# A change to a kernel

A Trainium2 kernel in raw Bass. Each change is traced through the code before it is run; then its result is given, and at the end why.

## The inputs

From the reference program:

~~~python
kernel_name = 'mk_xattn_ffn_d1_seqx_r4_76f07a'
~~~

The reference program's inputs, by name, type and shape:

~~~text
x: float32 [4, 1024, 256]
ctx_1024: float32 [4, 77, 256]
L0_xattn_Wq: float32 [256, 256]
L0_xattn_bq: float32 [256]
L0_xattn_Wk: float32 [256, 16]
L0_xattn_bk: float32 [16]
L0_xattn_Wv: float32 [256, 16]
L0_xattn_bv: float32 [16]
L0_xattn_Wo: float32 [256, 256]
L0_xattn_bo: float32 [256]
L0_ffn_W1: float32 [256, 1024]
L0_ffn_b1: float32 [1024]
L0_ffn_W2: float32 [1024, 256]
L0_ffn_b2: float32 [256]
~~~

## The kernel

This version passes the check below. Parts that the changes do not touch are left out, as marked.

~~~python
import concourse.bass as bass
from concourse import mybir
from contextlib import ExitStack
F32 = mybir.dt.float32
F32R = mybir.dt.float32r
ALU = mybir.AluOpType
ACT = mybir.ActivationFunctionType
AX = mybir.AxisListType
P = 128
NB, SEQ, D = 4, 1024, 256
KEYS = 77
HEADS, DH = 16, 16
FF = 1024
BLK = 512
NT = BLK // P
NBLK = NB * SEQ // BLK
BLK_PER_B = SEQ // BLK
KC = D // P
FC = FF // P
HH = P // DH
HALVES = HEADS // HH
GH = HH // 2
SROW = HH * KEYS
GROUPS = HEADS // GH
GD = GH * DH
GROW = GH * KEYS
PC = -(-SROW // P)
PW = PC * P
PAIRS = 3
UNITS = HALVES * NT
# ... lines 31 to 36 stand in the diff
    out_blk = out.rearrange("b (c t p) d -> (b c) p t d", t=NT, p=P)
    stack = ExitStack()
    def sb(name, shape, dt=F32):
        return stack.enter_context(nc.sbuf_tensor(name, shape, dt))
    def sem(name):
        return stack.enter_context(nc.semaphore(name))
    def f(ap):
        return ap.bitcast(F32)
    with stack:
        ident = sb("ident", [P, P])
        wq = sb("wq", [P, 2, KC, D], F32R)
        wo = sb("wo", [P, 2, KC, D], F32R)
        w1 = sb("w1", [P, 2, KC, FF], F32R)
        w2 = sb("w2", [P, 2, FC, D], F32R)
        bq_sb = sb("bq_sb", [GD, GROUPS])
        b1_sb = sb("b1_sb", [P, FC])
        bk_sb = sb("bk_sb", [P, 1])
        bo_bc = sb("bo_bc", [P, D])
# ... lines 55 to 60 stand in the diff
        k_mask = sb("k_mask", [P, GH])
        v_mask = sb("v_mask", [P, 2, PAIRS, GH])
        k_cur = sb("k_cur", [P, 2, GH, KEYS], F32R)
        v_cur = sb("v_cur", [P, 2, PAIRS, 2, P], F32R)
        x_sb = sb("x_sb", [P, NT, D])
        xb = sb("xb", [P, NT, D])
        xn = sb("xn", [P, NT, D])
        xnT = sb("xnT", [P, 2, KC, BLK], F32R)
        qT = sb("qT", [P, GROUPS, BLK], F32R)
        s_sub = sb("s_sub", [P, 2, PW])
        e_f = sb("e_f", [P, 2, PW])
        pT = sb("pT", [P, 2, HALVES, PC, BLK], F32R)
        att = sb("att", [P, HALVES, BLK])
        attT = sb("attT", [P, 2, HALVES, BLK], F32R)
        smax = sb("smax", [P, 2, HH])
        x2 = sb("x2", [P, NT, D])
        x2b = sb("x2b", [P, NT, D])
        xn2 = sb("xn2", [P, NT, D])
        x2nT = sb("x2nT", [P, 2, KC, BLK], F32R)
        h_f = sb("h_f", [P, 2, BLK])
        st = [sb(f"st{n}", [P, NT, 6]) for n in (1, 2)]
        mv = [sb(f"mv{n}", [P, NT, 2]) for n in (1, 2)]
        nmean = [sb(f"nmean{n}", [P, NT]) for n in (1, 2)]
        lnv = [sb(f"lnv{n}", [P, NT]) for n in (1, 2)]
        rstd = [sb(f"rstd{n}", [P, NT]) for n in (1, 2)]
        y2 = [sb(f"y2_{n}", [P, NT]) for n in (1, 2)]
# ... lines 87 to 92 stand in the diff
            w1_raw = tmp("w1_raw", [P, KC, FF])
            w2_raw = tmp("w2_raw", [P, FC, D])
            wo_raw = tmp("wo_raw", [P, KC, D])
            wq_raw = tmp("wq_raw", [P, KC, D])
            ctx_sb = tmp("ctx_sb", [KEYS, NB, D])
            ctxT = tmp("ctxT", [P, KC, NB * KEYS])
            wk_raw = tmp("wk_raw", [P, KC, DH])
            wk_rep = tmp("wk_rep", [P, KC, HH, DH])
            wv_sb = tmp("wv_sb", [P, KC, DH])
            v_f = tmp("v_f", [KEYS, NB, DH])
            v_all = tmp("v_all", [KEYS, 2, NB, DH])
        hT = sb("hT", [P, 2, FC, BLK], F32R)
        sel = x2b[0:KEYS, :, :].rearrange("k t d -> k (t d)")[:, 0:PW]
        s_ps = stack.enter_context(nc.psum_tensor("s_ps", [P, 4, 512], F32))
        t_ps = stack.enter_context(nc.psum_tensor("t_ps", [P, 2, 512], F32))
        g_ps = stack.enter_context(nc.psum_tensor("g_ps", [P, 2, 512], F32))
        t_flat = t_ps[:, :, :].rearrange("p a b -> p (a b)")
        kv_loaded, wk_loaded = sem("kv_loaded"), sem("wk_loaded")
        kv_bias_loaded, bias_loaded, ffn_bias_loaded = sem("kv_bias_loaded"), sem("bias_loaded"), sem("ffn_bias_loaded")
        wq_loaded, wo_loaded = sem("wq_loaded"), sem("wo_loaded")
# ... lines 113 to 119 stand in the diff
        lnv_done = [sem(f"lnv{n}_done") for n in (1, 2)]
        rstd_done = [sem(f"rstd{n}_done") for n in (1, 2)]
        refined = [sem(f"refined{n}") for n in (1, 2)]
        xn_done, xn2_done = sem("xn_done"), sem("xn2_done")
        xb_done, x2b_done = sem("xb_done"), sem("x2b_done")
        xnT_ps, xnT_hi, xnT_lo = sem("xnT_ps"), sem("xnT_hi"), sem("xnT_lo")
# ... lines 126 to 137 stand in the diff
                      w1[:, LO, c, h * 512:(h + 1) * 512], w1_loaded) for c in range(KC) for h in range(2)]
        w2_pieces = [(w2_raw[:, c:c + 2, :], w2[:, HI, c:c + 2, :], w2[:, LO, c:c + 2, :], w2_loaded)
                     for c in range(0, FC, 2)]
        pieces = w1_pieces + w2_pieces
        assert len(pieces) == UNITS
# ... lines 143 to 148 stand in the diff
            eng.dma_start(wq_raw[:, :, :], Wq.rearrange("(c p) n -> p c n", p=P)).then_inc(wq_loaded, 16)
            for h in range(HH):
                eng.dma_start(bk_sb[h * DH:(h + 1) * DH, :], bk.rearrange("(d a) -> d a", a=1)).then_inc(kv_bias_loaded, 16)
            eng.dma_start(bv_bc[:, :], bv.partition_broadcast(KEYS)).then_inc(kv_bias_loaded, 16)
            eng.dma_start(bq_sb[:, :], bq.rearrange("(g p) -> p g", p=GD), allow_slow_non_contiguous=True).then_inc(bias_loaded, 16)
            eng.dma_start(bo_bc[:, :], bo.partition_broadcast(P)).then_inc(bias_loaded, 16)
            eng.dma_start(wo_raw[:, :, :], Wo.rearrange("(c p) n -> p c n", p=P)).then_inc(wo_loaded, 16)
            eng.dma_start(w1_raw[:, :, :], W1.rearrange("(c p) n -> p c n", p=P)).then_inc(w1_loaded, 16)
            eng.dma_start(w2_raw[:, :, :], W2.rearrange("(c p) n -> p c n", p=P)).then_inc(w2_loaded, 16)
            eng.dma_start(b1_sb[:, :], b1.rearrange("(m p) -> p m", p=P), allow_slow_non_contiguous=True).then_inc(ffn_bias_loaded, 16)
            eng.dma_start(b2_bc[:, :], b2.partition_broadcast(P)).then_inc(ffn_bias_loaded, 16)
            def load_next(i):
                eng.wait_ge(xb_done, i + 1)
                eng.dma_start(x_sb[:, :, :], x_blk[i + 1]).then_inc(x_loaded, 16)
            def store(i):
                for tp in range(2):
                    eng.wait_ge(out_done, 2 * i + tp + 1)
                    eng.dma_start(out_blk[i][:, 2 * tp:2 * tp + 2, :],
                                  x2b[:, 2 * tp:2 * tp + 2, :]).then_inc(out_stored, 16)
            load_next(0)
            load_next(1)
            store(0)
            with eng.Fori(2, NBLK - 1) as i:
# ... lines 172 to 179 stand in the diff
                n = len(steps) * len(PASSES)
                j = 0
                for s in steps:
                    for a, b in PASSES:
# ... lines 184 to 195 stand in the diff
                        lambda b, c: xnT[:, b, c, :], range(KC)).then_inc(q_ps, 1)
            def scores(u):
                hf, t = divmod(u, NT)
                for j in range(2):
                    for a in (HI, LO):
                        last = nc.tensor.matmul(s_ps[:, 2 * (u % 2) + j, 0:GROW],
                                                qT[:, 2 * hf + j, t * P:(t + 1) * P],
                                                k_cur[:, a, :, :].rearrange("p h k -> p (h k)"),
                                                start=(a == HI), stop=(a == LO))
                last.then_inc(score_ps, 1)
# ... lines 206 to 226 stand in the diff
                    eng.wait_ge(sub_done, 8 * i + k + 1)
                    if k >= 1:
                        eng.wait_ge(e_done, 8 * i + k)
                    for c in range(PC):
                        last = nc.tensor.transpose(t_flat[:, c * P:(c + 1) * P],
                                                   s_sub[:, k % 2, c * P:(c + 1) * P], ident[:, :])
                    last.then_inc(subT_ps, 1)
                    if k + 2 < UNITS:
                        scores(k + 2)
                eng.wait_ge(v_ready, i + 1)
# ... lines 237 to 251 stand in the diff
                    eng.wait_ge(xnT_lo, 2 * (i + 2))
                eng.wait_ge(att_lo, 2 * (i + 1))
                for tp in range(2):
                    for t in (2 * tp, 2 * tp + 1):
                        last = mm3(t_ps[:, tp, (t % 2) * D:(t % 2 + 1) * D],
                                   lambda a, c: attT[:, a, c, t * P:(t + 1) * P],
                                   lambda b, c: wo[:, b, c, :], range(KC))
                    last.then_inc(o_ps, 1)
# ... lines 260 to 282 stand in the diff
            last.then_inc(setup_pe, 1)
            for b in range(NB):
                for c in range(KC):
                    last = nc.tensor.matmul(s_ps[0:KEYS, 3, b * DH:(b + 1) * DH],
# ... lines 287 to 298 stand in the diff
                                        sel[:, c * P:(c + 1) * P],
                                        v_all[:, :, :, :].rearrange("k a b d -> k (a b d)"),
                                        start=True, stop=True)
            last.then_inc(setup_pe, 1)
            eng.wait_ge(q_lo, GROUPS)
            eng.wait_ge(k_ready, 1)
# ... lines 305 to 321 stand in the diff
            eng.dma_start(wk_raw[:, :, :], Wk.rearrange("(c p) n -> p c n", p=P)).then_inc(wk_loaded, 16)
            eng.dma_start(wv_sb[:, :, :], Wv.rearrange("(c p) n -> p c n", p=P)).then_inc(wk_loaded, 16)
            eng.preload_act_table_set("natural_log_exp_and_others")
            def inv_std(n, i):
                eng.wait_ge(nmean_done[n], i + 1)
                nc.scalar.activation(lnv[n][:, :], mv[n][:, :, 1], ACT.Ln, bias=eps_sb[:, :]).then_inc(lnv_done[n], 1)
                eng.wait_ge(lnv_done[n], i + 1)
                nc.scalar.activation(rstd[n][:, :], lnv[n][:, :], ACT.Exp, scale=-0.5).then_inc(rstd_done[n], 1)
            def rows_high(dst, ps_done, done, i):
                for c in range(KC):
                    eng.wait_ge(ps_done, 2 * i + c + 1)
                    nc.scalar.activation(dst[:, HI, c, :], t_ps[:, c, :], ACT.Copy).then_inc(done, 1)
            def query_high(i, m):
                eng.wait_ge(q_ps, 2 * i + m + 1)
                for j in range(2):
                    nc.scalar.activation(qT[0:GD, 2 * m + j, :], s_ps[j * GD:(j + 1) * GD, m, :], ACT.Identity,
# ... lines 338 to 345 stand in the diff
                                     bias=b1_sb[:, k:k + 1]).then_inc(hf_done, 1)
            def step(i, ffn, more):
                for k in range(UNITS):
                    if ffn:
                        hidden(i - 1, k)
                    hf, t = divmod(k, NT)
                    eng.wait_ge(subT_ps, 8 * i + k + 1)
                    src = t_flat[:, 0:PW].rearrange("p (c t) -> p c t", t=P)
# ... lines 354 to 360 stand in the diff
                        raw, high, _, loaded = pieces[k]
                        eng.wait_ge(loaded, 16)
                        nc.scalar.activation(high, raw, ACT.Copy).then_inc(w_hi, 1)
                if more:
                    inv_std(0, i + 1)
                for g in range(4):
                    num, den = group_part(g)
                    hf = g // 2
                    eng.wait_ge(pv_ps, 4 * i + g + 1)
                    nc.scalar.activation(att[num, hf, :], s_ps[den, g, :], ACT.Ln).then_inc(log_done, 1)
                    eng.wait_ge(log_done, 4 * i + g + 1)
                    nc.scalar.activation(att[num, hf, :], att[num, hf, :], ACT.Exp, scale=-1.0).then_inc(inv_done, 1)
                    if g == 2:
                        att_high(i, 0)
                if more:
                    rows_high(xnT, xnT_ps, xnT_hi, i + 1)
                att_high(i, 1)
                if more:
                    query_high(i + 1, 0)
                    inv_std(1, i)
                    query_high(i + 1, 1)
                else:
                    inv_std(1, i)
                rows_high(x2nT, x2nT_ps, x2nT_hi, i)
            def att_high(i, hf):
                eng.wait_ge(att_done, 4 * i + 2 * hf + 2)
# ... lines 387 to 393 stand in the diff
            nc.scalar.activation(k_rep[:, HI, :].bitcast(F32R), s_ps[:, 2, 0:NB * KEYS], ACT.Identity,
                                 bias=bk_sb[:, :]).then_inc(setup_act, 1)
            eng.wait_ge(wq_loaded, 16)
            nc.scalar.activation(wq[:, HI, :, :], wq_raw[:, :, :], ACT.Copy).then_inc(w_hi, 1)
            rows_high(xnT, xnT_ps, xnT_hi, 0)
            eng.wait_ge(wo_loaded, 16)
            nc.scalar.activation(wo[:, HI, :, :], wo_raw[:, :, :], ACT.Copy).then_inc(w_hi, 1)
# ... lines 401 to 403 left out
            step(0, False, True)
            eng.wait_ge(ffn_bias_loaded, 32)
            step(1, True, True)
            with eng.Fori(2, NBLK - 1) as i:
                step(i, True, True)
            step(NBLK - 1, True, False)
            for k in range(FC):
                hidden(NBLK - 1, k)
        @block.vector
        def _(eng):
            def stats(n, src, i, tiles):
                for t in tiles:
                    nc.vector.bn_stats(st[n][:, t, :], src[:, t, :]).then_inc(stats_done[n], 1)
            def moments(n, i):
                for t in range(NT):
                    nc.vector.bn_aggr(mv[n][:, t, :], st[n][:, t, :]).then_inc(aggr_done[n], 1)
                eng.wait_ge(aggr_done[n], 4 * (i + 1))
                nc.vector.tensor_scalar(nmean[n][:, :], mv[n][:, :, 0], -1.0, None, ALU.mult).then_inc(nmean_done[n], 1)
            def normed(n, dst, src, done, i):
                eng.wait_ge(rstd_done[n], i + 1)
                nc.vector.tensor_tensor(y2[n][:, :], rstd[n][:, :], rstd[n][:, :], ALU.mult).then_inc(refined[n], 1)
                eng.wait_ge(refined[n], 4 * i + 1)
                nc.vector.scalar_tensor_tensor(vy2[n][:, :], mv[n][:, :, 1], EPS, y2[n][:, :],
                                               ALU.add, ALU.mult).then_inc(refined[n], 1)
                eng.wait_ge(refined[n], 4 * i + 2)
                nc.vector.tensor_scalar(corr[n][:, :], vy2[n][:, :], -0.5, 1.5, ALU.mult, ALU.add).then_inc(refined[n], 1)
                eng.wait_ge(refined[n], 4 * i + 3)
                nc.vector.tensor_tensor(istd[n][:, :], rstd[n][:, :], corr[n][:, :], ALU.mult).then_inc(refined[n], 1)
                eng.wait_ge(refined[n], 4 * i + 4)
                for t in range(NT):
                    nc.vector.tensor_scalar(dst[:, t, :], src[:, t, :], nmean[n][:, t:t + 1],
                                            istd[n][:, t:t + 1], ALU.add, ALU.mult).then_inc(done, 1)
            def rows_low(dst, high_done, done, i):
                for c in range(KC):
                    eng.wait_ge(high_done, 2 * i + c + 1)
                    nc.vector.tensor_tensor(dst[:, LO, c, :], t_ps[:, c, :], f(dst[:, HI, c, :]),
                                            ALU.subtract).then_inc(done, 1)
            def query_low(i, m):
                for j in range(2):
                    g = 2 * m + j
                    eng.wait_ge(q_hi, GROUPS * i + g + 1)
                    nc.vector.scalar_tensor_tensor(qT[GD:P, g, :], s_ps[j * GD:(j + 1) * GD, m, :],
# ... lines 446 to 451 stand in the diff
                                        e_f[:, k % 2, :].rearrange("p (c t) -> p c t", t=P),
                                        f(pT[:, HI, hf, :, t * P:(t + 1) * P]), ALU.subtract).then_inc(p_lo, 1)
            def att_low(i, hf):
# ... lines 455 to 476 stand in the diff
                        eng.wait_ge(subT_ps, 8 * i + k - 1)
                    eng.wait_ge(max_done, 8 * i + k + 1)
# ... lines 479 to 496 stand in the diff
                    num, _ = group_part(g)
                    eng.wait_ge(inv_done, 4 * i + g + 1)
                    nc.vector.tensor_tensor(att[num, g // 2, :], s_ps[num, g, :], att[num, g // 2, :],
                                            ALU.mult).then_inc(att_done, 1)
                    if g == 2:
                        att_low(i, 0)
                if more:
# ... lines 504 to 534 stand in the diff
            moments(0, 0)
            normed(0, xn, x_sb, xn_done, 0)
            eng.wait_ge(kv_bias_loaded, 16 * (HH + 1))
# ... lines 538 to 546 stand in the diff
            nc.vector.scalar_tensor_tensor(k_rep[:, LO, :].bitcast(F32R), s_ps[:, 2, 0:NB * KEYS], bk_sb[:, :],
                                           k_rep[:, HI, :], ALU.add, ALU.subtract).then_inc(setup_dve, 1)
            eng.wait_ge(w_hi, 1)
            nc.vector.tensor_tensor(wq[:, LO, :, :], wq_raw[:, :, :], f(wq[:, HI, :, :]),
                                    ALU.subtract).then_inc(w_lo, 1)
            rows_low(xnT, xnT_hi, xnT_lo, 0)
            eng.wait_ge(w_hi, 2)
            nc.vector.tensor_tensor(wo[:, LO, :, :], wo_raw[:, :, :], f(wo[:, HI, :, :]),
                                    ALU.subtract).then_inc(w_lo, 1)
            eng.wait_ge(bias_loaded, 32)
            query_low(0, 0)
            query_low(0, 1)
            eng.wait_ge(setup_pe, 4)
            nc.vector.tensor_copy(v_rows[:, 0:4, :, :, :].rearrange("p c a b d -> p (c a b d)"),
# ... lines 561 to 573 stand in the diff
                return nc.gpsimd.tensor_tensor(dst[:, :, :], src[:, :, :],
                                               row[:, :].unsqueeze(1).broadcast_to([P, NT, D]), ALU.add)
            def keys(i):
                b = i // BLK_PER_B
                for a in (HI, LO):
                    last = nc.gpsimd.tensor_tensor(
                        k_cur[:, a, :, :], k_rep[:, a, bass.ds(b * KEYS, KEYS)].unsqueeze(1).broadcast_to([P, GH, KEYS]),
                        k_mask[:, :].unsqueeze(2).broadcast_to([P, GH, KEYS]), ALU.mult)
                last.then_inc(k_ready, 1)
            def values(i):
                b = i // BLK_PER_B
                for gg in range(2):
                    num, _ = group_part(gg)
                    for a in (HI, LO):
                        last = nc.gpsimd.tensor_tensor(
                            v_cur[:, gg, :, a, num].rearrange("p j (h d) -> p j h d", d=DH),
                            v_rows[:, 2 * gg:2 * gg + PAIRS, a, bass.ds(b, 1), :].broadcast_to([P, PAIRS, GH, DH]),
                            v_mask[:, gg, :, :].unsqueeze(3).broadcast_to([P, PAIRS, GH, DH]), ALU.mult)
# ... lines 592 to 609 stand in the diff
                    eng.wait_ge(pv_ps, 4 * (i + 1))
                    values(i + 1)
# ... lines 612 to 617 stand in the diff
                                    base=0, pattern=[[-1, P]], channel_multiplier=1).then_inc(setup_pool, 1)
            nc.gpsimd.memset(sel[:, SROW:PW], 0.0)
# ... lines 620 to 625 stand in the diff
            nc.gpsimd.affine_select(out=p_mask[:, :], in_=p_mask[:, :], compare_op=ALU.is_ge, fill=0.0,
                                    base=0, pattern=[[-DH, HH]], channel_multiplier=1).then_inc(setup_pool, 1)
            row = [[2 * P - GROW, 2], [P, PAIRS], [-KEYS, GH]]
            nc.gpsimd.affine_select(out=v_mask[:, :, :, :], in_=v_mask[:, :, :, :], compare_op=ALU.is_ge, fill=0.0,
                                    base=0, pattern=row, channel_multiplier=1).then_inc(setup_pool, 1)
            eng.wait_ge(setup_pool, 6)
            nc.gpsimd.affine_select(out=p_mask[:, :], in_=p_mask[:, :], compare_op=ALU.is_ge, fill=0.0,
                                    base=DH - 1, pattern=[[DH, HH]], channel_multiplier=-1).then_inc(setup_pool, 1)
# ... lines 634 to 637 left out
            nc.gpsimd.tensor_tensor(k_mask[:, :], p_mask[:, 0:GH], p_mask[:, GH:HH], ALU.add).then_inc(setup_pool, 1)
            for gg in range(2):
                _, den = group_part(gg)
                for a in (HI, LO):
                    dst = v_cur[:, gg, :, a, den].rearrange("p j (h d) -> p j h d", d=DH)
# ... lines 643 to 654 stand in the diff
            step(1, True, True, False)
# ... lines 656 to 665 stand in the diff
    import numpy as _np
    import concourse.bacc as _bacc
    from concourse import mybir as _mybir
    from concourse.bass_utils import run_bass_kernel_spmd as _run
    nc = _bacc.Bacc("TRN2", target_bir_lowering=False, num_devices=1)
# ... lines 671 to 675 left out
    out = nc.dram_tensor("out_dram", (NB, SEQ, D), F32, kind="ExternalOutput").ap()
# ... lines 677 to 679 left out
~~~

## The check

Each version is built for the chip and then run in the instruction-level simulator with its race detector on. The run must end, and the outputs must be finite and agree with the reference within bounds. A version can fail by a data race, a semaphore race, a deadlock, NaN or inf, wrong values, a read of memory that it has not written, or a refusal by the build. The simulator fills memory that was never written with NaN and refuses most reads of bytes that still belong to an earlier tile.

## Change 1, to the kernel above

~~~diff
--- before.py
+++ after.py
@@ -31,6 +31,10 @@
 SCALE = float(DH) ** -0.5
 EPS = 1e-5
 HI, LO = 0, 1
+POOL_UNITS = (1, 3, 5)
+STAT_UNITS = (1, 3, 5, 6)
+POOL_HIDDEN = (3, 6)
+WARM = (9, 5, 6)
 PASSES = ((HI, HI), (LO, HI), (HI, LO))
 def xattn_ffn(nc, x, ctx, Wq, bq, Wk, bk, Wv, bv, Wo, bo, W1, b1, W2, b2, out):
     x_blk = x.rearrange("b (c t p) d -> (b c) p t d", t=NT, p=P)
@@ -55,6 +59,7 @@
         b2_bc = sb("b2_bc", [P, D])
         bv_bc = sb("bv_bc", [KEYS, DH])
         eps_sb = sb("eps_sb", [P, 1])
+        zero_sb = sb("zero_sb", [P, 1])
         k_rep = sb("k_rep", [P, 2, NB * KEYS])
         v_rows = sb("v_rows", [P, PC, 2, NB, DH])
         p_mask = sb("p_mask", [P, HH])
@@ -87,6 +92,7 @@
         vy2 = [sb(f"vy2_{n}", [P, NT]) for n in (1, 2)]
         corr = [sb(f"corr{n}", [P, NT]) for n in (1, 2)]
         istd = [sb(f"istd{n}", [P, NT]) for n in (1, 2)]
+        count2 = sb("count2", [P, NT])
         with ExitStack() as early:
             def tmp(name, shape):
                 return early.enter_context(nc.sbuf_tensor(name, shape, F32))
@@ -113,7 +119,8 @@
         w1_loaded, w2_loaded = sem("w1_loaded"), sem("w2_loaded")
         x_loaded, out_stored = sem("x_loaded"), sem("out_stored")
         setup_pool, setup_dve, setup_act, setup_pe = (sem(f"setup_{e}") for e in ("pool", "dve", "act", "pe"))
-        w_hi, w_lo = sem("w_hi"), sem("w_lo")
+        wk_repeated = sem("wk_repeated")
+        w_hi, w_lo, w_lo_pool = sem("w_hi"), sem("w_lo"), sem("w_lo_pool")
         stats_done = [sem(f"stats{n}_done") for n in (1, 2)]
         aggr_done = [sem(f"aggr{n}_done") for n in (1, 2)]
         nmean_done = [sem(f"nmean{n}_done") for n in (1, 2)]
@@ -126,12 +133,14 @@
         q_ps, q_hi, q_lo = sem("q_ps"), sem("q_hi"), sem("q_lo")
         k_ready, v_ready = sem("k_ready"), sem("v_ready")
         score_ps, max_done, sub_done = sem("score_ps"), sem("max_done"), sem("sub_done")
-        subT_ps, p_hi, e_done, p_lo = sem("subT_ps"), sem("p_hi"), sem("e_done"), sem("p_lo")
+        subT_ps, p_hi, e_done = sem("subT_ps"), sem("p_hi"), sem("e_done")
+        p_lo, p_lo_pool = sem("p_lo"), sem("p_lo_pool")
         pv_ps, log_done, inv_done, att_done = sem("pv_ps"), sem("log_done"), sem("inv_done"), sem("att_done")
         att_hi, att_lo = sem("att_hi"), sem("att_lo")
         o_ps, x2_done = sem("o_ps"), sem("x2_done")
         x2nT_ps, x2nT_hi, x2nT_lo = sem("x2nT_ps"), sem("x2nT_hi"), sem("x2nT_lo")
         h_ps, h_hi, hf_done, h_lo = sem("h_ps"), sem("h_hi"), sem("hf_done"), sem("h_lo")
+        h_hi_pool = sem("h_hi_pool")
         y_ps, out_done = sem("y_ps"), sem("out_done")
         block = stack.enter_context(nc.Block())
         w1_pieces = [(w1_raw[:, c, h * 512:(h + 1) * 512], w1[:, HI, c, h * 512:(h + 1) * 512],
@@ -143,6 +152,11 @@
         def group_part(g):
             a = (g % 2) * 64
             return slice(a, a + 64), slice(64 - a, 128 - a)
+        def prob_low_done(i, k):
+            before = [u for u in POOL_UNITS if u < k]
+            if k in POOL_UNITS:
+                return p_lo_pool, len(POOL_UNITS) * i + len(before) + 1
+            return p_lo, (UNITS - len(POOL_UNITS)) * i + k - len(before) + 1
         @block.sync
         def _(eng):
             eng.dma_start(x_sb[:, :, :], x_blk[0]).then_inc(x_loaded, 16)
@@ -172,8 +186,10 @@
                 load_next(i)
                 store(i - 1)
             store(NBLK - 2)
-            store(NBLK - 1)
-            eng.wait_ge(out_stored, 32 * NBLK)
+            for t in range(NT):
+                eng.wait_ge(out_done, 2 * (NBLK - 1) + t + 1)
+                eng.dma_start(out_blk[NBLK - 1][:, t, :], x2b[:, t, :]).then_inc(out_stored, 16)
+            eng.wait_ge(out_stored, 32 * (NBLK - 1) + 16 * NT)
         @block.tensor
         def _(eng):
             def mm3(o, lhs, rhs, steps):
@@ -184,12 +200,14 @@
                         last = nc.tensor.matmul(o, lhs(a, s), rhs(b, s), start=(j == 0), stop=(j == n - 1))
                         j += 1
                 return last
-            def transpose_rows(src, done):
-                for c in range(KC):
-                    for t in range(NT):
-                        last = nc.tensor.transpose(t_ps[:, c, t * P:(t + 1) * P],
-                                                   src[:, t, c * P:(c + 1) * P], ident[:, :])
-                    last.then_inc(done, 1)
+            def transpose_rows(src, src_done, done, i):
+                for t in range(NT):
+                    eng.wait_ge(src_done, 4 * i + t + 1)
+                    for c in range(KC):
+                        tr = nc.tensor.transpose(t_ps[:, c, t * P:(t + 1) * P],
+                                                 src[:, t, c * P:(c + 1) * P], ident[:, :])
+                        if t == NT - 1:
+                            tr.then_inc(done, 1)
             def queries():
                 for m in range(KC):
                     mm3(s_ps[:, m, :], lambda a, c: wq[:, a, c, m * P:(m + 1) * P],
@@ -206,21 +224,24 @@
             def ffn_in(k):
                 mm3(g_ps[:, k % 2, :], lambda a, c: w1[:, a, c, k * P:(k + 1) * P],
                     lambda b, c: x2nT[:, b, c, :], range(KC)).then_inc(h_ps, 1)
-            def ffn_out(tp, ps=g_ps, waits=None):
-                def hidden_rows(a, k, t):
-                    if waits is not None and t == 2 * tp and a == HI:
+            def ffn_out(t, out=None, waits=None):
+                def hidden_rows(a, k):
+                    if waits is not None and a == HI:
                         eng.wait_ge(h_lo, waits + k + 1)
                     return hT[:, a, k, t * P:(t + 1) * P]
-                for t in (2 * tp, 2 * tp + 1):
-                    last = mm3(ps[:, tp, (t % 2) * D:(t % 2 + 1) * D],
-                               lambda a, k: hidden_rows(a, k, t),
-                               lambda b, k: w2[:, b, k, :], range(FC))
-                last.then_inc(y_ps, 1)
-            def step(i, ffn, more):
+                if out is None:
+                    out = g_ps[:, t // 2, (t % 2) * D:(t % 2 + 1) * D]
+                mm3(out, hidden_rows,
+                    lambda b, k: w2[:, b, k, :], range(FC)).then_inc(y_ps, 1)
+            def step(i, ffn, more, ffn_before=True):
                 if ffn:
                     eng.wait_ge(x2nT_lo, 2 * i)
+                    if not ffn_before:
+                        eng.wait_ge(w_lo_pool, len(pieces))
                 for k in range(UNITS):
                     if ffn:
+                        if k == 1 and ffn_before:
+                            eng.wait_ge(out_done, 2 * (i - 1))
                         if k >= 2:
                             eng.wait_ge(hf_done, 8 * (i - 1) + k - 1)
                         ffn_in(k)
@@ -237,15 +258,17 @@
                 for g in range(4):
                     hf, gg = divmod(g, 2)
                     if gg == 0:
-                        eng.wait_ge(p_lo, 8 * i + NT * (hf + 1))
+                        for last_unit in (max(u for u in range(NT * (hf + 1)) if (u in POOL_UNITS) == pool)
+                                          for pool in (False, True)):
+                            eng.wait_ge(*prob_low_done(i, last_unit))
                     mm3(s_ps[:, g, :], lambda a, j: v_cur[:, gg, j, a, :],
                         lambda b, j: pT[:, b, hf, 2 * gg + j, :], range(PAIRS)).then_inc(pv_ps, 1)
                 if more:
-                    eng.wait_ge(xn_done, 4 * (i + 2))
-                    transpose_rows(xn, xnT_ps)
+                    transpose_rows(xn, xn_done, xnT_ps, i + 1)
                 if ffn:
                     eng.wait_ge(h_lo, 8 * i)
                     ffn_out(0)
+                    ffn_out(1)
                 if not ffn:
                     eng.wait_ge(w_lo, 2)
                 if more:
@@ -260,23 +283,31 @@
                 if more:
                     queries()
                 if ffn:
-                    ffn_out(1)
-                eng.wait_ge(xn2_done, 4 * (i + 1))
-                transpose_rows(xn2, x2nT_ps)
+                    ffn_out(2)
+                transpose_rows(xn2, xn2_done, x2nT_ps, i)
                 if more:
                     eng.wait_ge(q_lo, GROUPS * (i + 2))
                     eng.wait_ge(k_ready, i + 2)
                     scores(0)
+                if ffn:
+                    ffn_out(3)
+                if more:
                     scores(1)
+            def keep_warm(n):
+                for _ in range(n):
+                    nc.tensor.matmul(g_ps[:, 1, 0:P], ident[:, :], ident[:, :], start=True, stop=True)
             eng.wait_ge(setup_pool, 2)
+            keep_warm(WARM[0])
             eng.wait_ge(kv_loaded, 16)
             for c in range(KC):
                 for b in range(NB):
                     last = nc.tensor.transpose(s_ps[:, c, b * KEYS:(b + 1) * KEYS],
                                                ctx_sb[:, b, c * P:(c + 1) * P], ident[0:KEYS, 0:KEYS])
             last.then_inc(setup_pe, 1)
+            keep_warm(WARM[1])
             eng.wait_ge(setup_act, 1)
-            eng.wait_ge(setup_dve, 2)
+            eng.wait_ge(setup_dve, 1)
+            eng.wait_ge(wk_repeated, 1)
             for c in range(KC):
                 last = nc.tensor.matmul(s_ps[:, 2, 0:NB * KEYS], wk_rep[:, c, :, :].rearrange("p h d -> p (h d)"),
                                         ctxT[:, c, :], start=(c == 0), stop=(c == KC - 1))
@@ -287,12 +318,12 @@
                                             ctxT[:, c, b * KEYS:(b + 1) * KEYS], wv_sb[:, c, :],
                                             start=(c == 0), stop=(c == KC - 1))
             last.then_inc(setup_pe, 1)
-            eng.wait_ge(xn_done, 4)
-            transpose_rows(xn, xnT_ps)
+            transpose_rows(xn, xn_done, xnT_ps, 0)
+            keep_warm(WARM[2])
             eng.wait_ge(xnT_lo, 2)
             eng.wait_ge(w_lo, 1)
             queries()
-            eng.wait_ge(setup_dve, 5)
+            eng.wait_ge(setup_dve, 4)
             eng.wait_ge(setup_pool, 4)
             for c in range(PC):
                 last = nc.tensor.matmul(g_ps[:, c // 4, (c % 4) * P:(c % 4 + 1) * P],
@@ -305,17 +336,19 @@
             scores(0)
             scores(1)
             step(0, False, True)
-            step(1, True, True)
+            step(1, True, True, False)
             with eng.Fori(2, NBLK - 1) as i:
                 step(i, True, True)
             step(NBLK - 1, True, False)
             eng.wait_ge(x2nT_lo, 2 * NBLK)
             for k in range(FC):
+                if k == 1:
+                    eng.wait_ge(out_done, 2 * (NBLK - 1))
                 if k >= 2:
                     eng.wait_ge(hf_done, 8 * (NBLK - 1) + k - 1)
                 ffn_in(k)
-            ffn_out(0, t_ps, 8 * (NBLK - 1))
-            ffn_out(1, t_ps)
+            for t in range(NT):
+                ffn_out(t, s_ps[:, t, 0:D], 8 * (NBLK - 1) if t == 0 else None)
         @block.scalar
         def _(eng):
             eng.dma_start(ctx_sb[:, :, :], ctx.rearrange("b k d -> k b d")).then_inc(kv_loaded, 16)
@@ -338,8 +371,9 @@
                                          bias=bq_sb[:, 2 * m + j:2 * m + j + 1]).then_inc(q_hi, 1)
             def hidden(i, k):
                 eng.wait_ge(h_ps, 8 * i + k + 1)
-                nc.scalar.activation(hT[:, HI, k, :], g_ps[:, k % 2, :], ACT.Relu,
-                                     bias=b1_sb[:, k:k + 1]).then_inc(h_hi, 1)
+                if k not in POOL_HIDDEN:
+                    nc.scalar.activation(hT[:, HI, k, :], g_ps[:, k % 2, :], ACT.Relu,
+                                         bias=b1_sb[:, k:k + 1]).then_inc(h_hi, 1)
                 if k >= 2:
                     eng.wait_ge(h_lo, 8 * i + k - 1)
                 nc.scalar.activation(h_f[:, k % 2, :], g_ps[:, k % 2, :], ACT.Relu,
@@ -354,7 +388,7 @@
                     nc.scalar.activation(pT[:, HI, hf, :, t * P:(t + 1) * P], src, ACT.Exp,
                                          scale=SCALE).then_inc(p_hi, 1)
                     if k >= 2:
-                        eng.wait_ge(p_lo, 8 * i + k - 1)
+                        eng.wait_ge(*prob_low_done(i, k - 2))
                     nc.scalar.activation(e_f[:, k % 2, :], t_flat[:, 0:PW], ACT.Exp,
                                          scale=SCALE).then_inc(e_done, 1)
                     if not ffn:
@@ -387,7 +421,7 @@
                 nc.scalar.activation(attT[:, HI, hf, :], att[:, hf, :], ACT.Copy).then_inc(att_hi, 1)
             eng.wait_ge(setup_pe, 1)
             nc.scalar.activation(ctxT[:, :, :], s_ps[:, 0:KC, 0:NB * KEYS], ACT.Copy).then_inc(setup_act, 1)
-            eng.wait_ge(setup_dve, 2)
+            eng.wait_ge(setup_dve, 1)
             inv_std(0, 0)
             eng.wait_ge(kv_bias_loaded, 16 * (HH + 1))
             eng.wait_ge(setup_pe, 2)
@@ -446,6 +480,8 @@
                                                    bq_sb[:, g:g + 1], f(qT[0:GD, g, :]),
                                                    ALU.add, ALU.subtract).then_inc(q_lo, 1)
             def prob_low(i, k):
+                if k in POOL_UNITS:
+                    return
                 hf, t = divmod(k, NT)
                 eng.wait_ge(e_done, 8 * i + k + 1)
                 nc.vector.tensor_tensor(pT[:, LO, hf, :, t * P:(t + 1) * P],
@@ -455,22 +491,18 @@
                 eng.wait_ge(att_hi, 2 * i + hf + 1)
                 nc.vector.tensor_tensor(attT[:, LO, hf, :], att[:, hf, :], f(attT[:, HI, hf, :]),
                                         ALU.subtract).then_inc(att_lo, 1)
-            def result(i, tp, ps=g_ps):
-                eng.wait_ge(y_ps, 2 * i + tp + 1)
+            def result(i, tp):
+                eng.wait_ge(y_ps, 4 * i + 2 * tp + 2)
                 nc.vector.tensor_tensor(x2b[:, 2 * tp:2 * tp + 2, :],
-                                        ps[:, tp, :].rearrange("p (t d) -> p t d", d=D),
+                                        g_ps[:, tp, :].rearrange("p (t d) -> p t d", d=D),
                                         x2b[:, 2 * tp:2 * tp + 2, :], ALU.add).then_inc(out_done, 1)
-            def weight_low(k):
-                raw, high, low, _ = pieces[k]
-                eng.wait_ge(w_hi, 2 + k + 1)
-                nc.vector.tensor_tensor(low, raw, f(high), ALU.subtract).then_inc(w_lo, 1)
-            def step(i, ffn, more):
+            def step(i, ffn, more, ffn_before):
                 for k in range(UNITS):
                     eng.wait_ge(score_ps, 8 * i + k + 1)
                     s = s_ps[:, 2 * (k % 2):2 * (k % 2) + 2, 0:GROW].rearrange("p j (h k) -> p j h k", k=KEYS)
                     m = smax[:, k % 2, :].rearrange("p (j h) -> p j h", j=2)
                     nc.vector.tensor_reduce(m, s, AX.X, ALU.max).then_inc(max_done, 1)
-                    if more and k == 6:
+                    if more and k == 7:
                         eng.wait_ge(stats_done[0], 4 * (i + 2))
                     if k >= 2:
                         prob_low(i, k - 2)
@@ -479,18 +511,16 @@
                     nc.vector.tensor_tensor(s_sub[:, k % 2, 0:SROW].rearrange("p (j h k) -> p j h k", j=2, k=KEYS),
                                             s, m.unsqueeze(3).broadcast_to([P, 2, GH, KEYS]),
                                             ALU.subtract).then_inc(sub_done, 1)
-                    if more and 2 <= k < 2 + NT:
-                        if k == 2:
+                    if more and k in STAT_UNITS:
+                        if k == STAT_UNITS[0]:
                             eng.wait_ge(x_loaded, 16 * (i + 2))
-                        stats(0, x_sb, i + 1, [k - 2])
-                    if more and k == 6:
+                        stats(0, x_sb, i + 1, [STAT_UNITS.index(k)])
+                    if more and k == 7:
                         moments(0, i + 1)
-                    if not ffn and k >= 1:
-                        weight_low(k - 1)
+                    if ffn_before and k == 0:
+                        result(i - 2, 1)
                 prob_low(i, UNITS - 2)
                 prob_low(i, UNITS - 1)
-                if not ffn:
-                    weight_low(UNITS - 1)
                 if more:
                     normed(0, xn, x_sb, xn_done, i + 1)
                 for g in range(4):
@@ -504,31 +534,26 @@
                     rows_low(xnT, xnT_hi, xnT_lo, i + 1)
                 att_low(i, 1)
                 if ffn:
+                    eng.wait_ge(x2b_done, i)
                     result(i - 1, 0)
-                    eng.wait_ge(x2b_done, i)
                 for tp in range(2):
                     eng.wait_ge(o_ps, 2 * i + tp + 1)
                     nc.vector.tensor_tensor(x2[:, 2 * tp:2 * tp + 2, :],
                                             t_ps[:, tp, :].rearrange("p (t d) -> p t d", d=D),
                                             xb[:, 2 * tp:2 * tp + 2, :], ALU.add).then_inc(x2_done, 1)
-                for tp in range(2):
                     eng.wait_ge(x2_done, 2 * i + tp + 1)
                     stats(1, x2, i, (2 * tp, 2 * tp + 1))
                 eng.wait_ge(stats_done[1], 4 * (i + 1))
+                nc.vector.tensor_scalar(count2[:, :], st[1][:, :, 0], 2.0, None, ALU.mult)
+                moments(1, i)
                 if more:
                     query_low(i + 1, 0)
-                moments(1, i)
+                normed(1, xn2, x2, xn2_done, i)
                 if more:
                     query_low(i + 1, 1)
-                normed(1, xn2, x2, xn2_done, i)
-                if ffn:
-                    result(i - 1, 1)
                 rows_low(x2nT, x2nT_hi, x2nT_lo, i)
             nc.vector.memset(eps_sb[:, :], EPS)
             nc.vector.memset(s_sub[:, :, SROW:PW], 0.0).then_inc(setup_dve, 1)
-            eng.wait_ge(wk_loaded, 32)
-            nc.vector.tensor_copy(wk_rep[:, :, :, :],
-                                  wk_raw[:, :, :].unsqueeze(2).broadcast_to([P, KC, HH, DH])).then_inc(setup_dve, 1)
             eng.wait_ge(x_loaded, 16)
             stats(0, x_sb, 0, range(NT))
             eng.wait_ge(stats_done[0], 4)
@@ -538,9 +563,9 @@
             eng.wait_ge(setup_pe, 3)
             nc.vector.tensor_tensor(v_f[:, :, :], s_ps[0:KEYS, 3, 0:NB * DH].rearrange("k (b d) -> k b d", d=DH),
                                     bv_bc[:, :].unsqueeze(1).broadcast_to([KEYS, NB, DH]), ALU.add).then_inc(setup_dve, 1)
+            eng.wait_ge(setup_dve, 2)
+            nc.vector.tensor_copy(v_all[:, HI, :, :].bitcast(F32R), v_f[:, :, :]).then_inc(setup_dve, 1)
             eng.wait_ge(setup_dve, 3)
-            nc.vector.tensor_copy(v_all[:, HI, :, :].bitcast(F32R), v_f[:, :, :]).then_inc(setup_dve, 1)
-            eng.wait_ge(setup_dve, 4)
             nc.vector.tensor_tensor(v_all[:, LO, :, :].bitcast(F32R), v_f[:, :, :], v_all[:, HI, :, :],
                                     ALU.subtract).then_inc(setup_dve, 1)
             eng.wait_ge(setup_act, 2)
@@ -561,13 +586,17 @@
                                   g_ps[:, 0, :])
             nc.vector.tensor_copy(v_rows[:, 4, :, :, :].rearrange("p a b d -> p (a b d)"),
                                   g_ps[:, 1, 0:P]).then_inc(setup_dve, 1)
-            step(0, False, True)
-            step(1, True, True)
+            step(0, False, True, False)
+            step(1, True, True, False)
             with eng.Fori(2, NBLK - 1) as i:
-                step(i, True, True)
-            step(NBLK - 1, True, False)
-            result(NBLK - 1, 0, t_ps)
-            result(NBLK - 1, 1, t_ps)
+                step(i, True, True, True)
+            step(NBLK - 1, True, False, True)
+            result(NBLK - 2, 1)
+            eng.wait_ge(x2b_done, NBLK)
+            for t in range(NT):
+                eng.wait_ge(y_ps, 4 * (NBLK - 1) + t + 1)
+                nc.vector.tensor_tensor(x2b[:, t, :], s_ps[:, t, 0:D], x2b[:, t, :],
+                                        ALU.add).then_inc(out_done, 1)
         @block.gpsimd
         def _(eng):
             def plus_row(dst, src, row):
@@ -592,18 +621,37 @@
                 last.then_inc(v_ready, 1)
             def hidden_low(i, k):
                 eng.wait_ge(hf_done, 8 * i + k + 1)
+                if k in POOL_HIDDEN:
+                    nc.gpsimd.tensor_tensor(hT[:, HI, k, :], h_f[:, k % 2, :], zero_sb[:, :].broadcast_to([P, BLK]),
+                                            ALU.add).then_inc(h_hi_pool, 1)
+                    eng.wait_ge(h_hi_pool, len(POOL_HIDDEN) * i + POOL_HIDDEN.index(k) + 1)
                 nc.gpsimd.tensor_tensor(hT[:, LO, k, :], h_f[:, k % 2, :], f(hT[:, HI, k, :]),
                                         ALU.subtract).then_inc(h_lo, 1)
+            def prob_low(i, k):
+                hf, t = divmod(k, NT)
+                eng.wait_ge(e_done, 8 * i + k + 1)
+                nc.gpsimd.tensor_tensor(pT[:, LO, hf, :, t * P:(t + 1) * P],
+                                        e_f[:, k % 2, :].rearrange("p (c t) -> p c t", t=P),
+                                        f(pT[:, HI, hf, :, t * P:(t + 1) * P]), ALU.subtract).then_inc(p_lo_pool, 1)
             def x2_plus_bias(i):
                 eng.wait_ge(x2_done, 2 * (i + 1))
                 plus_row(x2b, x2, b2_bc).then_inc(x2b_done, 1)
+            def weight_low(k):
+                raw, high, low, _ = pieces[k]
+                eng.wait_ge(w_hi, 2 + k + 1)
+                nc.gpsimd.tensor_tensor(low, raw, f(high), ALU.subtract).then_inc(w_lo_pool, 1)
             def step(i, ffn, more, stored):
+                for k in range(UNITS):
+                    if ffn:
+                        hidden_low(i - 1, k)
+                    if k in POOL_UNITS:
+                        prob_low(i, k)
+                    if not ffn and k < len(w1_pieces):
+                        weight_low(k)
                 if ffn:
                     if stored:
                         eng.wait_ge(out_stored, 32 * (i - 1))
                     x2_plus_bias(i - 1)
-                    for k in range(FC):
-                        hidden_low(i - 1, k)
                 if more:
                     eng.wait_ge(score_ps, 8 * (i + 1))
                     keys(i + 1)
@@ -612,6 +660,10 @@
                     eng.wait_ge(x2_done, 2 * (i + 1))
                     eng.wait_ge(xn_done, 4 * (i + 2))
                     plus_row(xb, x_sb, bo_bc).then_inc(xb_done, 1)
+                if not ffn:
+                    for k in range(len(w1_pieces), len(pieces)):
+                        weight_low(k)
+            nc.gpsimd.memset(zero_sb[:, :], 0.0)
             nc.gpsimd.memset(ident[:, :], 0.0).then_inc(setup_pool, 1)
             eng.wait_ge(setup_pool, 1)
             nc.gpsimd.affine_select(out=ident[:, :], in_=ident[:, :], compare_op=ALU.not_equal, fill=1.0,
@@ -620,6 +672,9 @@
             eng.wait_ge(setup_pool, 2)
             nc.gpsimd.tensor_copy(sel[:, 0:SROW].rearrange("k (h j) -> k h j", j=KEYS),
                                   ident[0:KEYS, 0:KEYS].unsqueeze(1).broadcast_to([KEYS, HH, KEYS])).then_inc(setup_pool, 1)
+            eng.wait_ge(wk_loaded, 32)
+            nc.gpsimd.tensor_copy(wk_rep[:, :, :, :],
+                                  wk_raw[:, :, :].unsqueeze(2).broadcast_to([P, KC, HH, DH])).then_inc(wk_repeated, 1)
             nc.gpsimd.memset(p_mask[:, :], 1.0)
             nc.gpsimd.memset(v_mask[:, :, :, :], 1.0).then_inc(setup_pool, 1)
             eng.wait_ge(setup_pool, 4)
@@ -643,12 +698,12 @@
                     mask = v_mask[:, gg, :, :].unsqueeze(3).broadcast_to([P, PAIRS, GH, DH])
                     nc.gpsimd.tensor_scalar(dst, mask, 1.0 if a == HI else 0.0, 0.0, ALU.mult, ALU.add)
             eng.wait_ge(setup_pool, 9)
-            eng.wait_ge(setup_dve, 6)
+            eng.wait_ge(setup_dve, 5)
             keys(0)
             eng.wait_ge(bias_loaded, 32)
             eng.wait_ge(x_loaded, 16)
             plus_row(xb, x_sb, bo_bc).then_inc(xb_done, 1)
-            eng.wait_ge(setup_dve, 7)
+            eng.wait_ge(setup_dve, 6)
             values(0)
             step(0, False, True, False)
             eng.wait_ge(ffn_bias_loaded, 32)
@@ -656,10 +711,10 @@
             with eng.Fori(2, NBLK - 1) as i:
                 step(i, True, True, True)
             step(NBLK - 1, True, False, True)
+            for k in range(FC):
+                hidden_low(NBLK - 1, k)
             eng.wait_ge(out_stored, 32 * (NBLK - 1))
             x2_plus_bias(NBLK - 1)
-            for k in range(FC):
-                hidden_low(NBLK - 1, k)
 _INS = ["x", "ctx_1024", "L0_xattn_Wq", "L0_xattn_bq", "L0_xattn_Wk", "L0_xattn_bk", "L0_xattn_Wv",
         "L0_xattn_bv", "L0_xattn_Wo", "L0_xattn_bo", "L0_ffn_W1", "L0_ffn_b1", "L0_ffn_W2", "L0_ffn_b2"]
 def kernel(**inputs):
~~~

### Trace

1. Hunks in order.
- Constants `POOL_UNITS`, `STAT_UNITS`, `POOL_HIDDEN`, `WARM`; SBUF `zero_sb` [128,1], `count2` [128,4].
- Semaphores `wk_repeated`, `w_lo_pool`, `p_lo_pool`, `h_hi_pool`; helper `prob_low_done`.
- Sync: last block stored per tile, four DMAs.
- Tensor: per-tile waits in `transpose_rows`; `ffn_out` per tile, `y_ps` 4 per block; new `out_done` and `w_lo_pool` waits; `ffn_out(3)` after `scores(0)`; `keep_warm` into `g_ps[:, 1]`; final outputs into `s_ps[:, t, 0:D]`.
- Scalar: `hT` HI skipped for k = 3, 6; renumbered waits.
- Vector: `result(.,1)` deferred to the next-but-one step; `weight_low` and `wk_rep` copy removed; stats units moved; `count2` write; tail reordered.
- GpSimd: takes HI of hidden 3, 6, prob_low of units 1, 3, 5, `weight_low`, `wk_rep`; `x2_plus_bias` after the unit loop.

2. Setup counts. Vector `setup_dve` is now: memset 1, `v_f` 2, `v_all` HI 3, LO 4, `k_rep` LO 5, `v_rows` 6. Waits 1, 2, 3, 4, 5, 6 map to the same events, each one lower. `wk_rep` is covered by `wk_repeated` >= 1. `w_lo` now reaches only 2 (wq, wo); Tensor waits for 1 and 2. `w_lo_pool` reaches 8 after Pool step 0; `w_hi` reaches 10 in Scalar step 0. `keep_warm` is ordered after `setup_pool` 2, and the later `start=True` matmuls on `g_ps` complete after it in program order. `zero_sb` is written before the `ident` memset whose semaphore Pool then waits on.

3. `prob_low_done`. Vector units 0,2,4,6,7 give 5 per block: k=0→1, 2→2, 4→3, 6→4, 7→5. Pool 1,3,5→1,2,3. Tensor for hf=0 waits units 2 and 3; hf=1 waits 7 and 5. All match. Pool reads `pT` HI after `e_done`, which Scalar issues after `p_hi`; Vector used the identical wait. Pool operands are all SBUF.

4. Deadlock in the unit loop? Pool: hidden_low(k) needs `hf_done` k+1, prob_low(k) needs `e_done` k+1. Scalar hidden(k) needs `h_lo` of k-2; exp(k) needs prob low of k-2. All point backward. Tensor at k=1 of step i=2 waits `out_done` 2; Vector supplies it at k=0 with `result(0,1)`, waiting `y_ps` 4, given by `ffn_out(3)` in Tensor step 1. `x2b_done` i: Pool step i waits `out_stored` 32(i-1), needing store(i-2), `out_done` 2(i-2)+2, supplied at Vector k=0 of step i. Sync order: load_next(i-1) precedes store(i-2), waits `xb_done` i, given at the end of Pool step i-2 (setup gives 1, step j gives j+2). No cycle. load_next(i) waits `xb_done` i+1 from Pool step i-1, and Vector needs `x_loaded` 16(i+2)... at step i, k=1: load number i+2 is load_next(i), which follows store(i-2) in the queue, itself released at k=0. Satisfiable.

5. `g_ps` bank 0. `ffn_in(0)` of step i+1 overwrites it after `x2nT_lo` 2(i+1), which Vector raises after `result(i-1,0)`. Closed. `ffn_out(0,1)` follow `h_lo` 8i, hence `hf_done`. Bank 1: `ffn_out(2)`, `ffn_out(3)` write halves; the second `start` clears bits only after the first group ended. `ffn_in(1)` waits `out_done` 2(i-1). Final: wait 14, given by `result(6,1)`. Closed.

6. `hT` reuse. `ffn_out(3)` for block i-1 reads `hT` late; the next write of `hT[.,0]` waits `h_ps` from `ffn_in(0)`, issued later on Tensor, and matmuls complete in order. `hT` aliases the early raw tensors: Tensor step 1 waits `w_lo_pool` 8 before any `ffn_in`, so raw reads end first; `wk_rep` use ends in setup. Pool HI write then LO read is separated by `h_hi_pool`: i=0, k=3→1, k=6→2. Correct.

7. `x2` overwrite. Vector step i writes `x2` after `x2b_done` i. Pool `x2_plus_bias(i-1)` overwrites `x2b` after `out_stored` 32(i-1). For i=1 unstored: `x2b` aliases `sel`, read in setup, long ordered. `result(i-2,1)` precedes the store it waits on. Closed.

8. Semaphore `out_stored`. Stores share it; a wait for 32(i-1) with later stores not yet issuable, since store(i-1) needs `result(i-1,0)` after `x2b_done` i. Final wait 224+64=288. Final `out_done` waits 15..18 match four adds after count 14. `y_ps` final: 28+t+1. Final `s_ps` banks were last read by the att multiply, before `x2nT_lo` 16. Each t uses its own bank.

9. `transpose_rows`. `done` increments at t=3 for c=0 then c=1; earlier transposes complete first. Bank 0 read by Scalar while c=1 writes bank 1: different banks. The first transposes into `t_ps` now start after only `xn_done` 4i+1, still after Vector ops that follow `e_done` 8i+8 via `prob_low(i,7)` (unit 7 is Vector). For `xn2`: after both `x2` adds, whose `x2_done` was waited. Closed.

10. Removed wait in `prob_low`: Vector for k-2 in the pool set no longer waits `e_done`; `s_sub` reuse rests on `subT_ps` 8i+k-1, retained. `smax` slot reuse: reduce(k) overwrites `smax[k%2]` read by sub(k-2); `score_ps` k+1 follows Tensor's `sub_done` wait for k-2. Closed.

11. Stats for block i+1: units 1,3,5,6 give tiles 0..3; wait `stats_done[0]` at k=7, then `moments`. Scalar `inv_std(0)` waits `nmean_done`. Closed.

12. `count2`. `tensor_scalar(count2, st[1][:, :, 0], ...)` follows `wait stats_done[1]`, has no increment, and repeats each block: a write after write on Vector. Is it ordered? Later Vector instructions increment semaphores Vector waits on (`aggr_done`), and the queue is strict FIFO. The next `bn_stats` into `st[1]` comes a block later, after such waits. Its role is spacing between `bn_stats` and `bn_aggr`, where `query_low` stood before. Operands are fp32 SBUF, written.

13. Reordered tail. Scalar: query_high(0), `inv_std(1)`, query_high(1). Vector: moments, query_low(0), normed (needs `rstd_done`), query_low(1). Tensor: `transpose_rows(xn2)` then `q_lo`. No cycle. `scores(0)` writes `s_ps` 0,1 after `q_lo` full.

14. Pool `x2_plus_bias` final after `hidden_low` ×8; Tensor `h_lo` waits 56+k+1 satisfied; Vector waits `x2b_done` 8. Pool writes an F32R output with `tensor_tensor` add; Pool already writes `hT` LO as F32R. HI plus LO equals `h_f` whichever rounding applies. Step 0: Pool `weight_low(k)` waits `w_hi` 3+k, which Scalar gives after exp(k), needing only earlier prob lows.

15. No certain fault was found. The riskiest new access is the deferred read of `g_ps[:, 1]` by `result(i-2,1)` against `ffn_in(1)`, closed by `eng.wait_ge(out_done, 2 * (i - 1))`. Remaining risk is a race in lines left out. The forecast is a pass.

Verdict before the run: it passes the check (chance of passing: 66 in 100).

### Result

The version passed the check.

## Why change 1 passed

A near version failed with a data race:

~~~text
PsumBankConflict: PSUM bank conflict (core 0): DVE READ(t_ps) and the earlier PE WRITE(t_ps) both use PSUM bank 5, partitions 0-31, and nothing orders them: the earlier instruction is PE instruction #2470 and engine DVE is only synchronized with PE instructions through #2451.
Prior Instruction I-1654 :  PE Matmult out=[dt.float32@t_ps_set+768:[[1024, 128], [1, 256]]] in=[dt.float32r@w2_set+1536:[[4096, 128], [1, 256]], dt.float32r@hT_set+3456:[[8192, 128], [1, 128]]] start_tensor_calc=False stop_tensor_calc=False tile_size=(128, 128) tile_position=(0, 0) 
[cut]
~~~

From that version to this one (the hunks that bear on the fault; 8 others are left out):

~~~diff
--- before.py
+++ after.py
@@ -224,10 +225,12 @@
                 mm3(g_ps[:, k % 2, :], lambda a, c: w1[:, a, c, k * P:(k + 1) * P],
                     lambda b, c: x2nT[:, b, c, :], range(KC)).then_inc(h_ps, 1)
-            def ffn_out(t, ps=g_ps, waits=None):
+            def ffn_out(t, out=None, waits=None):
                 def hidden_rows(a, k):
                     if waits is not None and a == HI:
                         eng.wait_ge(h_lo, waits + k + 1)
                     return hT[:, a, k, t * P:(t + 1) * P]
-                mm3(ps[:, t // 2, (t % 2) * D:(t % 2 + 1) * D], hidden_rows,
+                if out is None:
+                    out = g_ps[:, t // 2, (t % 2) * D:(t % 2 + 1) * D]
+                mm3(out, hidden_rows,
                     lambda b, k: w2[:, b, k, :], range(FC)).then_inc(y_ps, 1)
             def step(i, ffn, more, ffn_before=True):
@@ -345,7 +348,6 @@
                     eng.wait_ge(hf_done, 8 * (NBLK - 1) + k - 1)
                 ffn_in(k)
-            ffn_out(0, t_ps, 8 * (NBLK - 1))
-            for t in range(1, NT):
-                ffn_out(t, t_ps)
+            for t in range(NT):
+                ffn_out(t, s_ps[:, t, 0:D], 8 * (NBLK - 1) if t == 0 else None)
         @block.scalar
         def _(eng):
@@ -591,8 +594,7 @@
             result(NBLK - 2, 1)
             eng.wait_ge(x2b_done, NBLK)
-            result(NBLK - 1, 0, t_ps)
-            for t in range(2, NT):
+            for t in range(NT):
                 eng.wait_ge(y_ps, 4 * (NBLK - 1) + t + 1)
-                nc.vector.tensor_tensor(x2b[:, t, :], t_ps[:, 1, (t - 2) * D:(t - 1) * D], x2b[:, t, :],
+                nc.vector.tensor_tensor(x2b[:, t, :], s_ps[:, t, 0:D], x2b[:, t, :],
                                         ALU.add).then_inc(out_done, 1)
         @block.gpsimd
~~~

The weakest place is the last block's output, where Vector adds one tile at a time while Tensor still accumulates the next. Tensor runs `ffn_out(t, s_ps[:, t, 0:D], ...)` and Vector waits on `y_ps` 4*(NBLK-1)+t+1, that is 29 to 32. Each `s_ps[:, t, :]` is 512 fp32, a whole bank, so the read of tile t and the write of tile t+1 lie in different banks.

The near version had the same per-tile waits for tiles 2 and 3 but put them in the two halves of `t_ps[:, 1]`. The matmul in the message writes `t_ps_set+768`, which is 512+256, tile 3's half, in bank 5. The unordered DVE read is tile 2's add, released at `y_ps` 31, before tile 3's group ends at 32: the matmul named reads `w2_set+1536` and `hT_set+3456`, the HI pass of k = 6 and so the 19th of tile 3's 24 matmuls, and #2470 is 19 past #2451, the end of tile 2's group.

The rule comes from the Trainium skill, "PSUM — Partial Sum Buffer": two engines on one bank and quadrant collide even at disjoint columns. The message agrees.

Inside the loop two tiles still share a `g_ps` bank. There `eng.wait_ge(y_ps, 4 * i + 2 * tp + 2)` holds the read until both tiles are complete, and `eng.wait_ge(out_done, 2 * (i - 1))` holds `ffn_in(1)` until the deferred read of `g_ps[:, 1]` ends. A chip run: not run.

The trace in hindsight. Step 8 decided it ("Each t uses its own bank"), with step 5.

Step 2: "same events, each one lower" is false for wait 1; old count 2 was the `wk_rep` copy, new count 1 is the `s_sub` memset.
Step 9: "`xn_done` 4i+1" mixes indices; in step i the wait is 4(i+1)+1 = 4i+5.
Step 14: "needing only earlier prob lows" omits `subT_ps` and `eng.wait_ge(loaded, 16)`.

Step 12's "role is spacing" was a guess. Step 7's "long ordered" cited no wait. Step 14 closed the Pool F32R write on existing code; the build accepted it. The simulator found no race in the left-out lines.

To carry over. When a change makes the wait on a matmul result finer, from per pair of tiles to per tile, check that the tile being read and the tile still being written lie in different PSUM banks; disjoint columns of one bank and quadrant are not enough.
